# A change to a kernel

A Trainium2 kernel in raw Bass. Each change is traced through the code before it is run; then its result is given, and at the end why.

## The inputs

From the reference program:

~~~python
kernel_name = 'mk_cond_resid_d1_seqx_r4_0f8c7d'
_drawn_inputs = setup_inputs
def setup_inputs(seed: int=0):
    np.random.seed(seed)
    _w = jnp.asarray
    def _rec_inputs():
        import jax
        import jax.numpy as jnp
        _rk = jax.random.key(seed)
        x = 7.22e-05 + 1 * jax.random.normal(jax.random.fold_in(_rk, 1), (16, 256, 256), jnp.float32)
        _lenS = 256 - jax.random.randint(jax.random.fold_in(_rk, 7), (16,), 0, max(1, 256 // 4) + 1, jnp.int32)
        _lenS2 = 256 - jax.random.randint(jax.random.fold_in(_rk, 8), (16,), 0, max(1, 256 // 4) + 1, jnp.int32)
        fside_BxSxS_0 = 4.13588e-05 + 0.999923 * jax.random.normal(jax.random.fold_in(_rk, 11), (16, 256, 256), jnp.float32)
        itok_B_0_5 = jax.random.randint(jax.random.fold_in(_rk, 12), (16,), 0, 6, jnp.int32)
        return (x, fside_BxSxS_0, itok_B_0_5)
    x, fside_BxSxS_0, itok_B_0_5 = _rec_inputs()
    def _L0_cond_setup():
        import jax, jax.numpy as jnp
        import numpy as np
        B, S, D = (8, 256, 256)
        NUM_STAGES = 6
        key = jax.random.key(seed)
        k1, k2, k3, k4, k5 = jax.random.split(key, 5)
        return {'query': jax.random.normal(k1, (B, S, D), dtype=jnp.float32), 'key': jax.random.normal(k2, (B, S, D), dtype=jnp.float32), 'value': jax.random.normal(k3, (B, S, D), dtype=jnp.float32), 'braak_embed': jax.random.normal(k4, (NUM_STAGES, D), dtype=jnp.float32), 'braak_stages': jax.random.randint(k5, (B,), 0, NUM_STAGES, dtype=jnp.int64)}
    _L0_cond_all = _L0_cond_setup()
    _L0_cond_in = {k: v for k, v in _L0_cond_all.items() if k in ('braak_embed',)}
    del _L0_cond_all
    return {'x': x, 'fside_BxSxS_0': fside_BxSxS_0, 'itok_B_0_5': itok_B_0_5, 'L0_cond_braak_embed': _L0_cond_in['braak_embed']}
def setup_inputs(seed=0):
    import zlib
    import numpy as np
    out = dict(_drawn_inputs(seed))
    spreads = {}
    factors = {}
    for name, (base, spread) in spreads.items():
        noise = np.random.default_rng([zlib.crc32(name.encode()), seed]).standard_normal(out[name].shape)
        drawn = base * np.exp(spread * noise) if base else spread * noise
        out[name] = jnp.asarray(drawn.astype(out[name].dtype))
    for name, factor in factors.items():
        out[name] = (out[name] * factor).astype(out[name].dtype)
    return out
~~~

## The kernel

This version passes the check below.

~~~python
import concourse.bass as bass
from concourse import mybir
from contextlib import ExitStack
def attention_with_stage_bias(nc, x, fside, itok, embed, out):
    F32, F32R, I32 = mybir.dt.float32, mybir.dt.float32r, mybir.dt.int32
    ALU, ACT, AX = mybir.AluOpType, mybir.ActivationFunctionType, mybir.AxisListType
    P = 128
    B, S, D = x.shape
    STAGES = embed.shape[0]
    HALVES = S // P
    CHUNKS = D // P
    x_by_batch = x.rearrange("b (p h) d -> p b (h d)", h=HALVES)
    fside_by_batch = fside.rearrange("b (p h) d -> p b (h d)", h=HALVES)
    out_by_batch = out.rearrange("b (p h) d -> p b (h d)", h=HALVES)
    with ExitStack() as ctx:
        def sb(name, shape, dt=F32):
            return ctx.enter_context(nc.sbuf_tensor(name, shape, dt))
        def ps(name, shape, dt=F32):
            return ctx.enter_context(nc.psum_tensor(name, shape, dt))
        def sem(name):
            return ctx.enter_context(nc.semaphore(name))
        x_all = sb("x_all", [P, B, HALVES * D])
        v_hi = sb("v_hi", [P, B, HALVES * D], F32R)
        v_lo = sb("v_lo", [P, B, HALVES * D], F32R)
        k_nat = [sb(f"k_nat{i}", [P, HALVES, D]) for i in range(2)]
        q_nat = [sb(f"q_nat{i}", [P, HALVES, D]) for i in range(2)]
        qT_hi = [sb(f"qT_hi{i}", [P, CHUNKS, S], F32R) for i in range(2)]
        qT_lo = [sb(f"qT_lo{i}", [P, CHUNKS, S], F32R) for i in range(2)]
        kT_hi = [sb(f"kT_hi{i}", [P, CHUNKS, S], F32R) for i in range(2)]
        kT_lo = [sb(f"kT_lo{i}", [P, CHUNKS, S], F32R) for i in range(2)]
        probs = [sb(f"probs{i}", [P, HALVES, S]) for i in range(2)]
        pT_hi = [sb(f"pT_hi{i}", [P, HALVES, S], F32R) for i in range(2)]
        pT_lo = [sb(f"pT_lo{i}", [P, HALVES, S], F32R) for i in range(2)]
        result = [sb(f"result{i}", [P, HALVES, D]) for i in range(2)]
        negmax = [sb(f"negmax{i}", [P, HALVES]) for i in range(2)]
        rowsum = [sb(f"rowsum{i}", [P, HALVES]) for i in range(2)]
        recip = [sb(f"recip{i}", [P, HALVES]) for i in range(2)]
        ident = sb("ident", [P, P])
        warm_up = sb("warm_up", [P, 512], mybir.dt.bfloat16)
        embed_sb = sb("embed_sb", [STAGES, S])
        itok_i = sb("itok_i", [STAGES, B], I32)
        itok_f = sb("itok_f", [STAGES, B])
        stage_i = sb("stage_i", [STAGES, 1], I32)
        stage_f = sb("stage_f", [STAGES, 1])
        onehot = sb("onehot", [STAGES, B])
        bias = sb("bias", [P, B, HALVES])
        qT_ps = [ps(f"qT_ps{i}", [P, CHUNKS, S]) for i in range(2)]
        kT_ps = [ps(f"kT_ps{i}", [P, CHUNKS, S]) for i in range(2)]
        pT_ps = ps("pT_ps", [P, HALVES, S])
        scores = [ps(f"scores{i}", [P, HALVES, S]) for i in range(2)]
        weighted = ps("weighted", [P, HALVES, D])
        bias_ps = scores[0]
        x_loaded = [sem(f"x_loaded{i}") for i in range(2)]
        k_loaded = [sem(f"k_loaded{i}") for i in range(2)]
        stored = [sem(f"stored{i}") for i in range(2)]
        small_loaded = sem("small_loaded")
        warm_up_ready = sem("warm_up_ready")
        ident_zeroed = sem("ident_zeroed")
        ident_ready = sem("ident_ready")
        stage_ready = sem("stage_ready")
        onehot_steps = sem("onehot_steps")
        bias_summed = sem("bias_summed")
        bias_ready = sem("bias_ready")
        q_ready = sem("q_ready")
        q_transposed = sem("q_transposed")
        k_transposed = sem("k_transposed")
        q_hi_ready = sem("q_hi_ready")
        q_lo_ready = sem("q_lo_ready")
        k_hi_ready = sem("k_hi_ready")
        k_lo_ready = sem("k_lo_ready")
        v_hi_ready = sem("v_hi_ready")
        v_lo_ready = sem("v_lo_ready")
        scores_ready = sem("scores_ready")
        max_ready = sem("max_ready")
        probs_ready = sem("probs_ready")
        p_transposed = sem("p_transposed")
        p_hi_ready = sem("p_hi_ready")
        p_lo_ready = sem("p_lo_ready")
        recip_ready = sem("recip_ready")
        weighted_ready = sem("weighted_ready")
        result_ready = sem("result_ready")
        first_bias_added = sem("first_bias_added")
        first_transposed = sem("first_transposed")
        first_hi = sem("first_hi")
        first_lo = sem("first_lo")
        half_weighted = sem("half_weighted")
        last_scores = sem("last_scores")
        last_max = sem("last_max")
        last_probs = sem("last_probs")
        last_transposed = sem("last_transposed")
        last_hi = sem("last_hi")
        last_lo = sem("last_lo")
        last_recip = sem("last_recip")
        last_weighted = sem("last_weighted")
        last_result = sem("last_result")
        LAST = B - 1
        first_qT_ps = [qT_ps[0], pT_ps]
        late_w_ps = [weighted[:, 0, :], scores[B % 2][:, 0, :]]
        last_s_ps = [scores[LAST % 2][:, 0, :], qT_ps[0][:, 0, :]]
        last_pT_ps = [kT_ps[0][:, :, 0:P], kT_ps[1][:, :, 0:P]]
        last_w_ps = [pT_ps[:, 0, :], qT_ps[1][:, 0, :]]
        block = ctx.enter_context(nc.Block())
        def landed(b, slot):
            return (b - slot) * 8 + 16
        def loop(engine, first, count, step):
            if LOOP:
                with engine.Fori(first, first + count - 1, 2) as b:
                    step(b, first % 2)
                    step(b + 1, (first + 1) % 2)
            else:
                for b in range(first, first + count):
                    step(b, b % 2)
        def after(b, n):
            return not isinstance(b, int) or b >= n
        def flat(tile):
            return tile.rearrange("p h d -> p (h d)")
        @block.sync
        def _(sp):
            def load_x(b, j):
                if after(b, 2):
                    sp.wait_ge(x_loaded[j], landed(b - 2, j))
                sp.dma_start(x_all[:, b, :], x_by_batch[:, b, :]).then_inc(x_loaded[j], 16)
            def load_k(b, j):
                if after(b, 2):
                    sp.wait_ge(k_transposed, b - 1)
                    sp.wait_ge(v_lo_ready, b - 1)
                sp.dma_start(flat(k_nat[j][:, :, :]), fside_by_batch[:, b, :]).then_inc(k_loaded[j], 16)
            def store(b, j):
                sp.wait_ge(result_ready, b + 1)
                sp.dma_start(out_by_batch[:, b, :], flat(result[j][:, :, :])).then_inc(stored[j], 16)
            def step(b, j):
                load_x(b + 3, 1 - j)
                load_k(b + 3, 1 - j)
                store(b - 2, j)
            sp.dma_start(itok_i[:, :], itok.rearrange("(o b) -> o b", o=1).broadcast_to([STAGES, B])
                         ).then_inc(small_loaded, 16)
            sp.dma_start(embed_sb[:, :], embed).then_inc(small_loaded, 16)
            load_k(0, 0)
            load_x(0, 0)
            load_x(1, 1)
            load_k(1, 1)
            for b in range(2, 5):
                load_x(b, b % 2)
                load_k(b, b % 2)
            loop(sp, 2, B - 6, step)
            for b in range(B - 4, B):
                if b + 3 < B:
                    load_x(b + 3, (b + 3) % 2)
                    load_k(b + 3, (b + 3) % 2)
                store(b - 2, b % 2)
            store(B - 2, B % 2)
            for h in range(HALVES):
                sp.wait_ge(last_result, h + 1)
                sp.dma_start(out_by_batch[:, LAST, h * D:(h + 1) * D],
                             result[LAST % 2][:, h, :]).then_inc(stored[LAST % 2], 16)
            sp.wait_ge(stored[B % 2], 16 * B // 2)
            sp.wait_ge(stored[LAST % 2], 16 * (B // 2 - 1 + HALVES))
        def bias_columns(b):
            return bias[:, b, :].rearrange("p (h o) -> p h o", o=1).broadcast_to([P, HALVES, D])
        @block.gpsimd
        def _(pool):
            nc.gpsimd.iota(stage_i[:, :], [[0, 1]], base=0, channel_multiplier=1).then_inc(stage_ready, 1)
            nc.gpsimd.memset(ident[:, :], 0.0).then_inc(ident_zeroed, 1)
            pool.wait_ge(ident_zeroed, 1)
            nc.gpsimd.affine_select(out=ident[:, :], in_=ident[:, :], compare_op=ALU.not_equal, fill=1.0,
                                    base=0, pattern=[[-1, P]], channel_multiplier=1).then_inc(ident_ready, 1)
            def add_bias(b, j):
                pool.wait_ge(x_loaded[j], landed(b, j))
                if after(b, 2):
                    pool.wait_ge(q_transposed, b - 1)
                nc.gpsimd.tensor_tensor(q_nat[j][:, :, :], x_all[:, b, :].rearrange("p (h d) -> p h d", h=HALVES),
                                        bias_columns(b), ALU.add).then_inc(q_ready, 1)
            def cut_v(b, j):
                pool.wait_ge(v_hi_ready, b + 1)
                nc.gpsimd.tensor_tensor(v_lo[:, b, :], flat(k_nat[j][:, :, :]), v_hi[:, b, :].bitcast(F32),
                                        ALU.subtract).then_inc(v_lo_ready, 1)
            def step(b, j):
                add_bias(b, j)
                cut_v(b, j)
            pool.wait_ge(bias_ready, 1)
            pool.wait_ge(q_ready, 1)
            add_bias(1, 1)
            pool.wait_ge(v_lo_ready, 1)
            cut_v(1, 1)
            loop(pool, 2, B - 2, step)
        @block.scalar
        def _(act):
            def q_hi(b, j):
                act.wait_ge(q_transposed, b + 1)
                if after(b, 2):
                    act.wait_ge(scores_ready, b - 1)
                nc.scalar.copy(qT_hi[j][:, :, :], qT_ps[j][:, :, :]).then_inc(q_hi_ready, 1)
            def k_hi(b, j):
                act.wait_ge(k_transposed, b + 1)
                if after(b, 2):
                    act.wait_ge(scores_ready, b - 1)
                nc.scalar.copy(kT_hi[j][:, :, :], kT_ps[j][:, :, :]).then_inc(k_hi_ready, 1)
            def v_hi_of(b, j):
                act.wait_ge(k_loaded[j], landed(b, j))
                nc.scalar.copy(v_hi[:, b, :], flat(k_nat[j][:, :, :])).then_inc(v_hi_ready, 1)
            def p_hi(b, j):
                act.wait_ge(p_transposed, b + 1)
                if after(b, 2):
                    act.wait_ge(weighted_ready, b - 1)
                nc.scalar.copy(pT_hi[j][:, :, :], pT_ps[:, :, :]).then_inc(p_hi_ready, 1)
            def exp_half(h, src, j):
                return nc.scalar.activation(probs[j][:, h, :], src, ACT.Exp, bias=negmax[j][:, h:h + 1],
                                            accum_out=rowsum[j][:, h:h + 1])
            def exp(b, j):
                act.wait_ge(max_ready, b + 1)
                if after(b, 2):
                    act.wait_ge(p_transposed, b - 1)
                    act.wait_ge(recip_ready, b - 1)
                for h in range(HALVES):
                    last = exp_half(h, scores[j][:, h, :], j)
                last.then_inc(probs_ready, 1)
            def step(b, j):
                q_hi(b + 1, 1 - j)
                p_hi(b - 1, 1 - j)
                k_hi(b + 1, 1 - j)
                v_hi_of(b + 2, j)
                exp(b, j)
            v_hi_of(0, 0)
            k_hi(0, 0)
            for h in range(HALVES):
                act.wait_ge((first_transposed, q_transposed)[h], 1)
                nc.scalar.copy(qT_hi[0][:, :, h * P:(h + 1) * P],
                               first_qT_ps[h][:, :, 0:P]).then_inc((first_hi, q_hi_ready)[h], 1)
            v_hi_of(1, 1)
            k_hi(1, 1)
            q_hi(1, 1)
            v_hi_of(2, 0)
            exp(0, 0)
            k_hi(2, 0)
            q_hi(2, 0)
            p_hi(0, 0)
            v_hi_of(3, 1)
            exp(1, 1)
            step(2, 0)
            loop(act, 3, B - 6, step)
            step(B - 3, 1)
            q_hi(LAST, 1)
            p_hi(B - 3, 1)
            k_hi(LAST, 1)
            exp(B - 2, 0)
            act.wait_ge(p_transposed, B - 2)
            act.wait_ge(recip_ready, B - 2)
            p_hi(B - 2, 0)
            act.wait_ge(last_max, 1)
            exp_half(0, last_s_ps[0], LAST % 2).then_inc(last_probs, 1)
            act.wait_ge(last_max, 2)
            exp_half(1, last_s_ps[1], LAST % 2).then_inc(last_probs, 1)
            act.wait_ge(weighted_ready, B - 2)
            for h in range(HALVES):
                act.wait_ge(last_transposed, h + 1)
                nc.scalar.copy(pT_hi[LAST % 2][:, :, h * P:(h + 1) * P], last_pT_ps[h]).then_inc(last_hi, 1)
        @block.vector
        def _(dve):
            nc.vector.memset(warm_up[:, :], 0.0).then_inc(warm_up_ready, 1)
            dve.wait_ge(stage_ready, 1)
            nc.vector.tensor_copy(stage_f[:, :], stage_i[:, :])
            dve.wait_ge(small_loaded, 32)
            nc.vector.tensor_copy(itok_f[:, :], itok_i[:, :]).then_inc(onehot_steps, 1)
            dve.wait_ge(onehot_steps, 1)
            nc.vector.tensor_scalar(onehot[:, :], itok_f[:, :], stage_f[:, 0:1], None,
                                    ALU.is_equal).then_inc(onehot_steps, 1)
            dve.wait_ge(bias_summed, 1)
            nc.vector.tensor_copy(bias[:, :, :].rearrange("p b h -> p h b"),
                                  bias_ps[:, :, 0:B]).then_inc(bias_ready, 1)
            dve.wait_ge(bias_ready, 1)
            dve.wait_ge(x_loaded[0], landed(0, 0))
            for h in range(HALVES):
                nc.vector.tensor_scalar(q_nat[0][:, h, :], x_all[:, 0, h * D:(h + 1) * D], bias[:, 0, h:h + 1],
                                        None, ALU.add).then_inc((first_bias_added, q_ready)[h], 1)
            def lo(dst, src, hi):
                return nc.vector.tensor_tensor(dst, src, hi.bitcast(F32), ALU.subtract)
            def q_lo(b, j):
                dve.wait_ge(q_hi_ready, b + 1)
                lo(qT_lo[j][:, :, :], qT_ps[j][:, :, :], qT_hi[j][:, :, :]).then_inc(q_lo_ready, 1)
            def k_lo(b, j):
                dve.wait_ge(k_hi_ready, b + 1)
                lo(kT_lo[j][:, :, :], kT_ps[j][:, :, :], kT_hi[j][:, :, :]).then_inc(k_lo_ready, 1)
            def p_lo(b, j):
                dve.wait_ge(p_hi_ready, b + 1)
                lo(pT_lo[j][:, :, :], pT_ps[:, :, :], pT_hi[j][:, :, :]).then_inc(p_lo_ready, 1)
            def reciprocal(b, j):
                dve.wait_ge(probs_ready, b + 1)
                nc.vector.reciprocal(recip[j][:, :], rowsum[j][:, :]).then_inc(recip_ready, 1)
            def maximum(b, j):
                dve.wait_ge(scores_ready, b + 1)
                nc.vector.tensor_reduce(negmax[j][:, :], scores[j][:, :, :], axis=AX.X, op=ALU.max,
                                        negate=True).then_inc(max_ready, 1)
            def finish_half(b, h, src, j):
                return nc.vector.scalar_tensor_tensor(result[j][:, h, :], src, recip[j][:, h:h + 1],
                                                      x_all[:, b, h * D:(h + 1) * D], ALU.mult, ALU.add)
            def finish(b, j):
                dve.wait_ge(weighted_ready, b + 1)
                dve.wait_ge(recip_ready, b + 1)
                if after(b, 2):
                    dve.wait_ge(stored[j], landed(b - 2, j))
                for h in range(HALVES):
                    last = finish_half(b, h, weighted[:, h, :], j)
                last.then_inc(result_ready, 1)
            def step(b, j):
                finish(b - 2, j)
                q_lo(b + 1, 1 - j)
                p_lo(b - 1, 1 - j)
                reciprocal(b - 1, 1 - j)
                maximum(b, j)
                k_lo(b + 1, 1 - j)
            dve.wait_ge(v_hi_ready, 1)
            lo(v_lo[:, 0, :], flat(k_nat[0][:, :, :]), v_hi[:, 0, :]).then_inc(v_lo_ready, 1)
            k_lo(0, 0)
            for h in range(HALVES):
                dve.wait_ge((first_hi, q_hi_ready)[h], 1)
                lo(qT_lo[0][:, :, h * P:(h + 1) * P], first_qT_ps[h][:, :, 0:P],
                   qT_hi[0][:, :, h * P:(h + 1) * P]).then_inc((first_lo, q_lo_ready)[h], 1)
            k_lo(1, 1)
            q_lo(1, 1)
            maximum(0, 0)
            maximum(1, 1)
            k_lo(2, 0)
            q_lo(2, 0)
            p_lo(0, 0)
            reciprocal(0, 0)
            step(2, 0)
            step(3, 1)
            loop(dve, 4, B - 6, step)
            finish(B - 4, 0)
            q_lo(LAST, 1)
            p_lo(B - 3, 1)
            reciprocal(B - 3, 1)
            maximum(B - 2, 0)
            k_lo(LAST, 1)
            finish(B - 3, 1)
            def finish_late(h):
                dve.wait_ge((half_weighted, weighted_ready)[h], (1, B - 1)[h])
                if h == 0:
                    dve.wait_ge(recip_ready, B - 1)
                    dve.wait_ge(stored[B % 2], landed(B - 4, B % 2))
                last = finish_half(B - 2, h, late_w_ps[h], B % 2)
                if h == 1:
                    last.then_inc(result_ready, 1)
            for h in range(HALVES):
                dve.wait_ge(last_scores, h + 1)
                nc.vector.tensor_reduce(negmax[LAST % 2][:, h:h + 1], last_s_ps[h], axis=AX.X, op=ALU.max,
                                        negate=True).then_inc(last_max, 1)
            p_lo(B - 2, 0)
            reciprocal(B - 2, 0)
            dve.wait_ge(last_probs, HALVES)
            nc.vector.reciprocal(recip[LAST % 2][:, :], rowsum[LAST % 2][:, :]).then_inc(last_recip, 1)
            for h in range(HALVES):
                dve.wait_ge(last_hi, h + 1)
                lo(pT_lo[LAST % 2][:, :, h * P:(h + 1) * P], last_pT_ps[h],
                   pT_hi[LAST % 2][:, :, h * P:(h + 1) * P]).then_inc(last_lo, 1)
                if h == 0:
                    finish_late(0)
            finish_late(1)
            dve.wait_ge(last_recip, 1)
            dve.wait_ge(stored[LAST % 2], landed(LAST - 2, LAST % 2))
            for h in range(HALVES):
                dve.wait_ge(last_weighted, h + 1)
                finish_half(LAST, h, last_w_ps[h], LAST % 2).then_inc(last_result, 1)
        @block.tensor
        def _(pe):
            def keep_clock_up(count, columns):
                for _ in range(count):
                    nc.tensor.matmul(weighted[:, :, :].rearrange("p h d -> p (h d)")[:, 0:columns],
                                     warm_up[:, 0:P], warm_up[:, 0:columns], start=True, stop=True)
            pe.wait_ge(warm_up_ready, 1)
            keep_clock_up(7, 512)
            pe.wait_ge(small_loaded, 32)
            pe.wait_ge(onehot_steps, 2)
            by_half = embed_sb[:, :].rearrange("g (p h) -> g h p", h=HALVES)
            for h in range(HALVES):
                last = nc.tensor.matmul(bias_ps[:, h, 0:B], by_half[:, h, :], onehot[:, :], start=True, stop=True)
            last.then_inc(bias_summed, 1)
            pe.wait_ge(ident_ready, 1)
            def transpose(dst, src):
                for c in range(CHUNKS):
                    for h in range(HALVES):
                        last = nc.tensor.transpose(dst[:, c, h * P:(h + 1) * P],
                                                   src[:, h, c * P:(c + 1) * P], ident[:, :])
                return last
            def product(dst, h, terms, await_lo=(), part=range(3)):
                for n in part:
                    left, right = terms[n]
                    if n and await_lo:
                        pe.wait_ge(*await_lo[n - 1])
                    for c in range(CHUNKS):
                        last = nc.tensor.matmul(dst, left[:, c, h * P:(h + 1) * P], right[:, c, :],
                                                start=n == 0 and c == 0, stop=n == 2 and c == CHUNKS - 1)
                return last
            def transpose_q(b, j):
                pe.wait_ge(q_ready, b + 1)
                if after(b, 2):
                    pe.wait_ge(q_lo_ready, b - 1)
                transpose(qT_ps[j], q_nat[j]).then_inc(q_transposed, 1)
            def transpose_k(b, j):
                pe.wait_ge(k_loaded[j], landed(b, j))
                if after(b, 2):
                    pe.wait_ge(k_lo_ready, b - 1)
                transpose(kT_ps[j], k_nat[j]).then_inc(k_transposed, 1)
            def transpose_p(b, j):
                pe.wait_ge(probs_ready, b + 1)
                if after(b, 1):
                    pe.wait_ge(p_lo_ready, b)
                else:
                    pe.wait_ge(q_lo_ready, 1)
                transpose(pT_ps, probs[j]).then_inc(p_transposed, 1)
            def score_terms(j):
                return [(qT_hi[j], kT_hi[j]), (qT_lo[j], kT_hi[j]), (qT_hi[j], kT_lo[j])]
            def score(b, j):
                pe.wait_ge(k_hi_ready, b + 1)
                pe.wait_ge(q_hi_ready, b + 1)
                if after(b, 2):
                    pe.wait_ge(probs_ready, b - 1)
                product(scores[j][:, 0, :], 0, score_terms(j), [(q_lo_ready, b + 1), (k_lo_ready, b + 1)])
                product(scores[j][:, 1, :], 1, score_terms(j)).then_inc(scores_ready, 1)
            def value_terms(b, j):
                hi, lo = (v[:, b, :].rearrange("p (h d) -> p h d", h=HALVES) for v in (v_hi, v_lo))
                return [(pT_hi[j], hi), (pT_hi[j], lo), (pT_lo[j], hi)]
            def await_weigh(b):
                pe.wait_ge(p_hi_ready, b + 1)
                if after(b, 1):
                    pe.wait_ge(result_ready, b)
            def weigh(b, j):
                await_weigh(b)
                product(weighted[:, 0, :], 0, value_terms(b, j), [(v_lo_ready, b + 1), (p_lo_ready, b + 1)])
                product(weighted[:, 1, :], 1, value_terms(b, j)).then_inc(weighted_ready, 1)
            def step(b, j):
                transpose_q(b + 1, 1 - j)
                transpose_k(b + 1, 1 - j)
                transpose_p(b - 1, 1 - j)
                score(b, j)
                weigh(b - 1, 1 - j)
            transpose_k(0, 0)
            for h in range(HALVES):
                pe.wait_ge((first_bias_added, q_ready)[h], 1)
                for c in range(CHUNKS):
                    last = nc.tensor.transpose(first_qT_ps[h][:, c, 0:P], q_nat[0][:, h, c * P:(c + 1) * P], ident[:, :])
                last.then_inc((first_transposed, q_transposed)[h], 1)
            transpose_k(1, 1)
            pe.wait_ge(bias_ready, 1)
            pe.wait_ge(k_hi_ready, 1)
            pe.wait_ge(first_hi, 1)
            product(scores[0][:, 0, :], 0, score_terms(0), part=range(1))
            transpose_q(1, 1)
            product(scores[0][:, 0, :], 0, score_terms(0), [(first_lo, 1), (k_lo_ready, 1)], part=range(1, 3))
            pe.wait_ge(q_hi_ready, 1)
            product(scores[0][:, 1, :], 1, score_terms(0), [(q_lo_ready, 1), (k_lo_ready, 1)]).then_inc(scores_ready, 1)
            pe.wait_ge(k_hi_ready, 2)
            pe.wait_ge(q_hi_ready, 2)
            k_first = [score_terms(1)[n] for n in (0, 2, 1)]
            product(scores[1][:, 0, :], 0, k_first, [(k_lo_ready, 2), (q_lo_ready, 2)])
            product(scores[1][:, 1, :], 1, k_first).then_inc(scores_ready, 1)
            transpose_k(2, 0)
            transpose_q(2, 0)
            transpose_p(0, 0)
            score(2, 0)
            weigh(0, 0)
            transpose_q(3, 1)
            transpose_k(3, 1)
            transpose_p(1, 1)
            weigh(1, 1)
            step(3, 1)
            loop(pe, 4, B - 6, step)
            transpose_q(LAST, 1)
            transpose_k(LAST, 1)
            transpose_p(B - 3, 1)
            score(B - 2, 0)
            await_weigh(B - 3)
            await_lo = [(v_lo_ready, B - 2), (p_lo_ready, B - 2)]
            product(weighted[:, 0, :], 0, value_terms(B - 3, 1), await_lo)
            last_await_lo = [(q_lo_ready, B), (k_lo_ready, B)]
            pe.wait_ge(q_hi_ready, B)
            pe.wait_ge(k_hi_ready, B)
            pe.wait_ge(probs_ready, B - 2)
            product(last_s_ps[0], 0, score_terms(1), last_await_lo, part=range(2))
            product(weighted[:, 1, :], 1, value_terms(B - 3, 1)).then_inc(weighted_ready, 1)
            product(last_s_ps[0], 0, score_terms(1), last_await_lo, part=range(2, 3)).then_inc(last_scores, 1)
            transpose_p(B - 2, 0)
            product(last_s_ps[1], 1, score_terms(1)).then_inc(last_scores, 1)
            def transpose_last(h):
                pe.wait_ge(last_probs, h + 1)
                for c in range(CHUNKS):
                    last = nc.tensor.transpose(last_pT_ps[h][:, c, :],
                                               probs[LAST % 2][:, h, c * P:(c + 1) * P], ident[:, :])
                last.then_inc(last_transposed, 1)
            await_weigh(B - 2)
            await_lo = [(v_lo_ready, B - 1), (p_lo_ready, B - 1)]
            product(late_w_ps[0], 0, value_terms(B - 2, 0), await_lo, part=range(2))
            transpose_last(0)
            product(late_w_ps[0], 0, value_terms(B - 2, 0), await_lo, part=range(2, 3)).then_inc(half_weighted, 1)
            product(late_w_ps[1], 1, value_terms(B - 2, 0), part=range(2))
            transpose_last(1)
            product(late_w_ps[1], 1, value_terms(B - 2, 0), part=range(2, 3)).then_inc(weighted_ready, 1)
            for h in range(HALVES):
                pe.wait_ge(last_hi, h + 1)
                product(last_w_ps[h], h, value_terms(LAST, LAST % 2),
                        [(v_lo_ready, B), (last_lo, h + 1)]).then_inc(last_weighted, 1)
LOOP = True
_INS = ["x", "fside_BxSxS_0", "itok_B_0_5", "L0_cond_braak_embed"]
def kernel(**inputs):
    import numpy as _np
    import concourse.bacc as _bacc
    from concourse import mybir as _mybir
    from concourse.bass_utils import run_bass_kernel_spmd as _run
    nc = _bacc.Bacc("TRN2", target_bir_lowering=False, num_devices=1)
    arrays, args = {}, []
    for name in _INS:
        a = _np.ascontiguousarray(inputs[name])
        arrays[f"in_{name}_dram"] = a
        args.append(nc.dram_tensor(f"in_{name}_dram", a.shape, _mybir.dt.from_np(a.dtype), kind="ExternalInput").ap())
    out = nc.dram_tensor("out_dram", inputs["x"].shape, _mybir.dt.float32, kind="ExternalOutput").ap()
    attention_with_stage_bias(nc, *args, out)
    r = _run(nc, [arrays], core_ids=[0])
    return r.results[0]["out_dram"]
~~~

## The check

Each version is built for the chip and then run in the instruction-level simulator with its race detector on. The run must end, and the outputs must be finite and agree with the reference within bounds. A version can fail by a data race, a semaphore race, a deadlock, NaN or inf, wrong values, a read of memory that it has not written, or a refusal by the build. The simulator fills memory that was never written with NaN and refuses most reads of bytes that still belong to an earlier tile.

## Change 1, to the kernel above

~~~diff
--- before.py
+++ after.py
@@ -95,6 +95,7 @@
         last_result = sem("last_result")
         LAST = B - 1
         first_qT_ps = [qT_ps[0], pT_ps]
+        early_w_ps = [weighted[:, 0, :], kT_ps[0][:, 0, :]]
         late_w_ps = [weighted[:, 0, :], scores[B % 2][:, 0, :]]
         last_s_ps = [scores[LAST % 2][:, 0, :], qT_ps[0][:, 0, :]]
         last_pT_ps = [kT_ps[0][:, :, 0:P], kT_ps[1][:, :, 0:P]]
@@ -229,14 +230,18 @@
             v_hi_of(1, 1)
             k_hi(1, 1)
             q_hi(1, 1)
-            v_hi_of(2, 0)
+            k_hi(2, 0)
             exp(0, 0)
-            k_hi(2, 0)
             q_hi(2, 0)
             p_hi(0, 0)
+            v_hi_of(2, 0)
+            exp(1, 1)
             v_hi_of(3, 1)
-            exp(1, 1)
-            step(2, 0)
+            p_hi(1, 1)
+            exp(2, 0)
+            q_hi(3, 1)
+            k_hi(3, 1)
+            v_hi_of(4, 0)
             loop(act, 3, B - 6, step)
             step(B - 3, 1)
             q_hi(LAST, 1)
@@ -318,12 +323,17 @@
             k_lo(1, 1)
             q_lo(1, 1)
             maximum(0, 0)
+            k_lo(2, 0)
             maximum(1, 1)
-            k_lo(2, 0)
             q_lo(2, 0)
             p_lo(0, 0)
             reciprocal(0, 0)
-            step(2, 0)
+            maximum(2, 0)
+            p_lo(1, 1)
+            reciprocal(1, 1)
+            finish(0, 0)
+            q_lo(3, 1)
+            k_lo(3, 1)
             step(3, 1)
             loop(dve, 4, B - 6, step)
             finish(B - 4, 0)
@@ -332,30 +342,35 @@
             reciprocal(B - 3, 1)
             maximum(B - 2, 0)
             k_lo(LAST, 1)
-            finish(B - 3, 1)
-            def finish_late(h):
-                dve.wait_ge((half_weighted, weighted_ready)[h], (1, B - 1)[h])
+            def finish_by_halves(b, h, src, j):
                 if h == 0:
-                    dve.wait_ge(recip_ready, B - 1)
-                    dve.wait_ge(stored[B % 2], landed(B - 4, B % 2))
-                last = finish_half(B - 2, h, late_w_ps[h], B % 2)
-                if h == 1:
-                    last.then_inc(result_ready, 1)
-            for h in range(HALVES):
+                    dve.wait_ge(half_weighted, b - (B - 3) + 1)
+                    dve.wait_ge(recip_ready, b + 1)
+                    dve.wait_ge(stored[j], landed(b - 2, j))
+                    finish_half(b, 0, src, j)
+                else:
+                    dve.wait_ge(weighted_ready, b + 1)
+                    finish_half(b, 1, src, j).then_inc(result_ready, 1)
+            def last_maximum(h):
                 dve.wait_ge(last_scores, h + 1)
                 nc.vector.tensor_reduce(negmax[LAST % 2][:, h:h + 1], last_s_ps[h], axis=AX.X, op=ALU.max,
                                         negate=True).then_inc(last_max, 1)
+            def last_p_lo(h):
+                dve.wait_ge(last_hi, h + 1)
+                lo(pT_lo[LAST % 2][:, :, h * P:(h + 1) * P], last_pT_ps[h],
+                   pT_hi[LAST % 2][:, :, h * P:(h + 1) * P]).then_inc(last_lo, 1)
+            finish_by_halves(B - 3, 0, early_w_ps[0], 1)
+            last_maximum(0)
+            finish_by_halves(B - 3, 1, early_w_ps[1], 1)
+            last_maximum(1)
             p_lo(B - 2, 0)
             reciprocal(B - 2, 0)
             dve.wait_ge(last_probs, HALVES)
             nc.vector.reciprocal(recip[LAST % 2][:, :], rowsum[LAST % 2][:, :]).then_inc(last_recip, 1)
-            for h in range(HALVES):
-                dve.wait_ge(last_hi, h + 1)
-                lo(pT_lo[LAST % 2][:, :, h * P:(h + 1) * P], last_pT_ps[h],
-                   pT_hi[LAST % 2][:, :, h * P:(h + 1) * P]).then_inc(last_lo, 1)
-                if h == 0:
-                    finish_late(0)
-            finish_late(1)
+            last_p_lo(0)
+            finish_by_halves(B - 2, 0, late_w_ps[0], 0)
+            finish_by_halves(B - 2, 1, late_w_ps[1], 0)
+            last_p_lo(1)
             dve.wait_ge(last_recip, 1)
             dve.wait_ge(stored[LAST % 2], landed(LAST - 2, LAST % 2))
             for h in range(HALVES):
@@ -449,19 +464,23 @@
             product(scores[0][:, 0, :], 0, score_terms(0), [(first_lo, 1), (k_lo_ready, 1)], part=range(1, 3))
             pe.wait_ge(q_hi_ready, 1)
             product(scores[0][:, 1, :], 1, score_terms(0), [(q_lo_ready, 1), (k_lo_ready, 1)]).then_inc(scores_ready, 1)
-            pe.wait_ge(k_hi_ready, 2)
-            pe.wait_ge(q_hi_ready, 2)
-            k_first = [score_terms(1)[n] for n in (0, 2, 1)]
-            product(scores[1][:, 0, :], 0, k_first, [(k_lo_ready, 2), (q_lo_ready, 2)])
-            product(scores[1][:, 1, :], 1, k_first).then_inc(scores_ready, 1)
+            def score_early(b, j):
+                pe.wait_ge(k_hi_ready, b + 1)
+                pe.wait_ge(q_hi_ready, b + 1)
+                if after(b, 2):
+                    pe.wait_ge(probs_ready, b - 1)
+                k_first = [score_terms(j)[n] for n in (0, 2, 1)]
+                product(scores[j][:, 0, :], 0, k_first, [(k_lo_ready, b + 1), (q_lo_ready, b + 1)])
+                product(scores[j][:, 1, :], 1, k_first).then_inc(scores_ready, 1)
             transpose_k(2, 0)
+            score_early(1, 1)
             transpose_q(2, 0)
             transpose_p(0, 0)
-            score(2, 0)
+            score_early(2, 0)
+            transpose_p(1, 1)
             weigh(0, 0)
             transpose_q(3, 1)
             transpose_k(3, 1)
-            transpose_p(1, 1)
             weigh(1, 1)
             step(3, 1)
             loop(pe, 4, B - 6, step)
@@ -471,13 +490,13 @@
             score(B - 2, 0)
             await_weigh(B - 3)
             await_lo = [(v_lo_ready, B - 2), (p_lo_ready, B - 2)]
-            product(weighted[:, 0, :], 0, value_terms(B - 3, 1), await_lo)
+            product(early_w_ps[0], 0, value_terms(B - 3, 1), await_lo).then_inc(half_weighted, 1)
             last_await_lo = [(q_lo_ready, B), (k_lo_ready, B)]
             pe.wait_ge(q_hi_ready, B)
             pe.wait_ge(k_hi_ready, B)
             pe.wait_ge(probs_ready, B - 2)
             product(last_s_ps[0], 0, score_terms(1), last_await_lo, part=range(2))
-            product(weighted[:, 1, :], 1, value_terms(B - 3, 1)).then_inc(weighted_ready, 1)
+            product(early_w_ps[1], 1, value_terms(B - 3, 1)).then_inc(weighted_ready, 1)
             product(last_s_ps[0], 0, score_terms(1), last_await_lo, part=range(2, 3)).then_inc(last_scores, 1)
             transpose_p(B - 2, 0)
             product(last_s_ps[1], 1, score_terms(1)).then_inc(last_scores, 1)
~~~

### Trace

1. The hunks in order.
 - New view `early_w_ps`: `weighted[:, 0, :]` and `kT_ps[0][:, 0, :]`.
 - ACT prologue: now v1, k1, q1, k2, exp0, q2, p0, v2, exp1, v3, p1, exp2, q3, k3, v4, then the loop from 3. Touches kT_hi, v_hi, pT_hi, probs.
 - DVE prologue: max0, k2, max1, q2, p0, recip0, max2, p1, recip1, finish0, q3, k3, then `step(3, 1)`.
 - DVE tail: finish(13) split in halves and interleaved with the last maxima; finish(14) runs between the two last p_lo halves. Semaphore `half_weighted` is now waited at 1 and 2.
 - PE prologue: `score_early` for batches 1 and 2; transpose_k(2) moves ahead of score 1, transpose_p(1) ahead of weigh(0).
 - PE tail: weigh(13) writes the two views and increments `half_weighted`.

2. Counts, with B=16. Old ACT sequence before the loop: v 0-4, k 0-3, q 0-3, p 0-1, exp 0-2. The new one gives the same sets, each in ascending order. DVE likewise: k_lo 0-3, q_lo 0-3, p_lo 0-1, reciprocal 0-1, maximum 0-2, finish 0. PE: transposes of q and k 0-3, p 0-1, scores 0-2, weigh 0-1. The counters entering the loops therefore keep their values.

3. Does transpose_k(2) before score 1 lock up? It waits `k_loaded[0]` >= landed(2,0)=32 and `k_lo_ready` >= 1. SP's load_k(2) needs `k_transposed` 1 and `v_lo_ready` 1, both produced earlier. ACT's k_hi(2) then needs `k_transposed` 3 and `scores_ready` 1; score 0 precedes the transpose on PE. score_early(1) needs k_hi and q_hi at 2, issued by ACT before k_hi(2), and k_lo, q_lo at 2, issued by DVE before max0. No cycle.

4. Is kT_hi[0] or kT_lo[0] overwritten while score 0 reads? k_hi(2) carries `act.wait_ge(scores_ready, b - 1)` = 1. k_lo(2) follows `maximum(0, 0)`, which waits `scores_ready` 1, and also waits `k_hi_ready` 3. kT_ps[0] itself is rewritten only after k_lo(0), which followed k_hi(0). Closed.

5. score_early(2) writes scores[0], formerly read by max0 and exp0. `pe.wait_ge(probs_ready, b - 1)` gives 1, so exp0 is complete, and exp0 waited `max_ready` 1. Its term order (0, 2, 1) pairs position 1, (qT_hi, kT_lo), with `k_lo_ready` 3 and position 2, (qT_lo, kT_hi), with `q_lo_ready` 3. DVE produces both before max2. `start` and `stop` go by position, so each group opens and closes once; half 1 begins after half 0 is finished, although in the same bank.

6. The next links. transpose_p(0): `probs_ready` 1, `q_lo_ready` 1 (pT_ps was `first_qT_ps[1]`). transpose_p(1): `probs_ready` 2 and `p_lo_ready` 1. ACT's exp1 waits `max_ready` 2; DVE's max1 precedes q2 and p0. v2 sits in front of exp1 and needs load_k(2) only. DVE's max2 now precedes p_lo(1): it needs `scores_ready` 3, and score_early(2) precedes transpose_p(1) on PE, depending on q_lo(2) which DVE did before. max2 writes negmax[0], whose reader exp0 was covered by recip0's `probs_ready` 1. exp2 overwrites probs[0] and rowsum[0] under waits `p_transposed` 1 and `recip_ready` 1.

7. Does the delayed v_hi(2) starve anything? Pool's cut_v(2) waits `v_hi_ready` 3, then add_bias(3) yields `q_ready` 4 for transpose_q(3). v2 comes after p_hi(0) on ACT, which needs transpose_p(0); that is ahead of transpose_q(3). Load_k(4) waits `v_lo_ready` 3 and feeds v4 (`k_loaded[0]` 48), last in the ACT prologue. Also v3 needs load_k(3): `k_transposed` 2, `v_lo_ready` 2. All earlier.

8. weigh reads v_hi in its first term before any v_lo wait. For batch 0 and 1, v_hi is issued on ACT ahead of the p_hi that `await_weigh` observes; batch 2's v_hi also precedes p_hi(2) in loop step 3. ScalarE is strict FIFO by the Trainium skill's PSUM page, and every copy here keeps that order. The remaining waits: weigh(1) needs `result_ready` 1, from finish(0), which waits `weighted_ready` 1 and `recip_ready` 1 and sits before q_lo(3) on DVE. Thus transposes 3 issue, weigh(1) proceeds, finish(1) in step 3 gets `weighted_ready` 2. p_hi(1)'s pT_hi[1] and p_lo(1)'s pT_lo[1] are first uses.

9. First loop trip on PE, step(3) then b=4: transpose_q(4) `q_ready` 5, `q_lo_ready` 3; score 3 `probs_ready` 2; weigh(2) `result_ready` 2. A middle trip, b=8, is unchanged text with unchanged counters.

10. Tail, bank of kT_ps[0]. Its last contents are batch 14's k transpose, read by k_hi(14) and k_lo(14). score(14) waits `k_lo_ready` 15, so early half 1 writes a free bank. The open last-score group (parts 0 and 1, before early half 1) lies in scores[1], another bank, so the first-matmul clear does not reach it; the PSUM page of the Trainium skill limits that clear to the written bank. Then `last_pT_ps[0]` reuses kT_ps[0] in transpose_last(0). It follows `await_weigh(B - 2)`: `result_ready` 14, incremented by finish(13) half 1, the reader. Closed.

11. weighted bank: finish(13) half 0 reads it while PE writes kT_ps[0], scores[1], pT_ps, qT_ps[0]. The next weighted write is also behind `result_ready` 14. No same-bank overlap.

12. `half_weighted`: PE increments at batch 13 and 14. DVE waits `b - (B - 3) + 1` = 1 and 2. One engine increments, in order.

13. Tail cycle test. DVE: half 0 (1), last_maximum(0) needs `last_scores` 1, from PE after early half 1; no wait on DVE in between except `q_lo_ready`, `k_lo_ready` 16, p_lo 14, already done. Half 1 then needs `weighted_ready` 14. last_maximum(1) needs transpose_p(14): `probs_ready` 15, from exp(14), whose `max_ready` 15 is earlier. p_lo(14) needs p_hi(14). `last_probs` 2 needs `last_max` 2. last_p_lo(0) needs transpose_last(0). finish(14,0) needs `half_weighted` 2 (p_lo 15 done); finish(14,1) needs transpose_last(1), served by `last_probs` 2. last_p_lo(1) waits `last_hi` 2, from ACT, no later DVE work required; PE's final half 1 waits `last_lo` 2 after. Completes.

14. Tail overwrites: recip[1] is rewritten behind `last_probs` 2, and ACT's second last exp waited `last_max` 2, which DVE raises after finish(13).

15. Operands: early_w_ps[1] is a 256-column fp32 slice in one bank, written by TensorE, read by VectorE as the only PSUM input of the scalar_tensor_tensor. Legal.

16. Weighed: no fault found. The riskiest access is the new product half in kT_ps[0], closed by `pe.wait_ge(result_ready, b)` inside `await_weigh(B - 2)`. The forecast is a pass.

Verdict before the run: it passes the check (chance of passing: 91 in 100).

### Result

The version passed the check.

## Why change 1 passed

A near version failed with a data race:

~~~text
PsumBankConflict: PSUM bank conflict (core 0): DVE READ(weighted) and the earlier PE WRITE(weighted) both use PSUM bank 7, partitions 0-31, and nothing orders them: the earlier instruction is PE instruction #545 and engine DVE is only synchronized with PE instructions through #535.
Prior Instruction I-1010 :  PE Matmult out=[dt.float32@weighted_set+256:[[512, 128], [1, 256]]] in=[dt.float32r@v_hi_set+6912:[[8192, 128], [1, 256]], dt.float32r@pT_lo1_set+384:[[512, 128], [1, 128]]] start_tensor_calc=False stop_tensor_calc=True tile_size=(128, 128) tile_position=(0, 0)  update:S[weighted_ready]++1
[cut]
~~~

From that version to this one:

~~~diff
--- before.py
+++ after.py
@@ -96,4 +96,5 @@
         LAST = B - 1
         first_qT_ps = [qT_ps[0], pT_ps]
+        early_w_ps = [weighted[:, 0, :], kT_ps[0][:, 0, :]]
         late_w_ps = [weighted[:, 0, :], scores[B % 2][:, 0, :]]
         last_s_ps = [scores[LAST % 2][:, 0, :], qT_ps[0][:, 0, :]]
@@ -359,7 +360,7 @@
                 lo(pT_lo[LAST % 2][:, :, h * P:(h + 1) * P], last_pT_ps[h],
                    pT_hi[LAST % 2][:, :, h * P:(h + 1) * P]).then_inc(last_lo, 1)
-            finish_by_halves(B - 3, 0, weighted[:, 0, :], 1)
+            finish_by_halves(B - 3, 0, early_w_ps[0], 1)
             last_maximum(0)
-            finish_by_halves(B - 3, 1, weighted[:, 1, :], 1)
+            finish_by_halves(B - 3, 1, early_w_ps[1], 1)
             last_maximum(1)
             p_lo(B - 2, 0)
@@ -490,5 +491,5 @@
             await_weigh(B - 3)
             await_lo = [(v_lo_ready, B - 2), (p_lo_ready, B - 2)]
-            product(weighted[:, 0, :], 0, value_terms(B - 3, 1), await_lo).then_inc(half_weighted, 1)
+            product(early_w_ps[0], 0, value_terms(B - 3, 1), await_lo).then_inc(half_weighted, 1)
             last_await_lo = [(q_lo_ready, B), (k_lo_ready, B)]
             pe.wait_ge(q_hi_ready, B)
@@ -496,5 +497,5 @@
             pe.wait_ge(probs_ready, B - 2)
             product(last_s_ps[0], 0, score_terms(1), last_await_lo, part=range(2))
-            product(weighted[:, 1, :], 1, value_terms(B - 3, 1)).then_inc(weighted_ready, 1)
+            product(early_w_ps[1], 1, value_terms(B - 3, 1)).then_inc(weighted_ready, 1)
             product(last_s_ps[0], 0, score_terms(1), last_await_lo, part=range(2, 3)).then_inc(last_scores, 1)
             transpose_p(B - 2, 0)
~~~

The place most likely to break is the split finish of batch 13. `finish_by_halves(B - 3, 0, early_w_ps[0], 1)` waits for PE only through `half_weighted` 1, so DVE reads `weighted[:, 0, :]` while PE is free to go on to half 1. In the near version half 1 went to `weighted[:, 1, :]`, the same 2 KiB bank. Its message names that pair: a DVE read of `weighted` against a PE write at `weighted_set+256`, with `update:S[weighted_ready]++1`. The operand offset 6912 is 13 × 512 + 256, which is batch 13, chunk 1.

Disjoint columns do not help: the PSUM page says to guard by bank × quadrant, and the message applies the same rule. The kernel before the change called `finish(B - 3, 1)`, which waited `weighted_ready` 14, after both halves.

Here `early_w_ps` puts half 1 in `kT_ps[0][:, 0, :]`. That bank is free, since `score(B - 2, 0)` waited `k_lo_ready` 15 and `k_lo` follows `k_hi`. It is next written by `transpose_last(0)`, behind `await_weigh(B - 2)`, which waits `result_ready` 14, incremented by the half 1 read. The next write of `weighted` stands behind the same wait.

On a chip. No chip run of this version is shown, and a pass in the simulator leaves that open.

The trace in hindsight. The forecast was right. Steps 10 and 11 decided it: step 10 shows the `kT_ps[0]` bank free before early half 1 and guarded after it by `result_ready` 14. Step 11 lists the banks PE writes during the half 0 read, `weighted` not among them, which is exactly the pair the near version's message reports. The recounted values hold: landed(2,0) = 32, landed(4,0) = 48, landed(11,1) = 96, landed(12,0) = 112, and `half_weighted` 1 and 2. The pass also agrees with the cycle tests of steps 3, 7 and 13, and no step rested on left-out lines.

To carry over. When one engine begins reading the first half of a PSUM result before the other half is computed, check that the second half's writes go to another bank, and that this bank's earlier readers and next writer are ordered by waits.
